# A change to a kernel

A Trainium2 kernel in raw Bass. Each change is traced through the code before it is run; then its result is given, and at the end why.

## The inputs

The reference program's inputs, by name, type and shape:

~~~text
L0_attn_x: float32 [4, 512, 128]
L0_attn_qkv_w: float32 [384, 128]
L0_attn_qkv_b: float32 [384]
L0_attn_proj_w: float32 [128, 128]
L0_attn_proj_b: float32 [128]
L0_attn_rel_emb: float32 [16, 199, 8]
L0_ffn_gate_w: float32 [8, 128]
L0_ffn_w1: float32 [8, 128, 352]
L0_ffn_w2: float32 [8, 352, 128]
L0_ffn_w3: float32 [8, 128, 352]
L0_ffn_sw1: float32 [128, 192]
L0_ffn_sw2: float32 [192, 128]
L0_ffn_sw3: float32 [128, 192]
~~~

## The kernel

This version passes the check below. Parts that the changes do not touch are left out, as marked.

~~~python
from contextlib import ExitStack
import concourse.bass as bass
from concourse import mybir
ALU = mybir.AluOpType
ACT = mybir.ActivationFunctionType
AX = mybir.AxisListType.X
F32 = mybir.dt.float32
F32R = mybir.dt.float32r
BF16 = mybir.dt.bfloat16
P = 128
B, N, D = 4, 512, 128
NT = N // P
E, EH, SH = 8, 352, 192
EPS = 1e-5
H, HD = 16, 8
NJ = H // 4
REACH = 99
NREL = 2 * REACH + 1
RW = NREL + 1
WIN = P + 2 * (REACH + 1)
OFF = P - (REACH + 1)
NEG = -1e8
QW = 232
QL = 32
QP = QL + NREL + QL + 1
ROW = H * QP
QS = P * (ROW + 1)
# ... lines 28 to 31 left out
XC = [SC] + [EC] * E
UNITS = [(x, c) for x in range(E + 1) for c in range(len(XC[x]))]
NU = len(UNITS)
WUP = SH + E * EH
WUP_AT = [0] + [SH + e * EH for e in range(E)]
WUP_PARTS = [(0, SH)] + [(SH + i * 2 * EH, SH + (i + 1) * 2 * EH) for i in range(E // 2)]
SMALL_AT = [0, E, E + 6, E + 6 + NJ, E + 6 + 2 * NJ, E + 6 + 2 * NJ + E * E]
WIDE_AT = [0, NJ * P, 2 * NJ * P] + [2 * NJ * P + i * D for i in range(1, 5)]
# ... lines 40 to 47 stand in the diff
for i in range(NJ):
    SIDE += [("piece", 4 * i + g) for g in range(4)] + [("proj", NJ + i)]
SIDE += [("piece", m) for m in range(4 * NJ, PIECES)]
def merged_order():
    order, k = [], 1
    for u, (xi, c) in enumerate(UNITS):
# ... lines 54 to 65 left out
AHEAD = (17, 20)
def on_scalar(section, m):
    return m % 4 != 0 if section == MERGED else m % 2 == 1
def moved(section, m):
    act = sum(on_scalar(section, k) for k in range(m + 1))
    return (m + 1 - act, act)
def rl_slot(n):
    return (n - (NR - NSLOT)) % NSLOT
# ... lines 74 to 83 stand in the diff
            steps.append(("low", n - 1))
        if 0 <= n - 3 < NT * H:
            steps += [("turn", n - 3), ("exp", n - 3)]
        m = n - 5
        if 0 <= m < NT * H:
            steps.append(("pv", m))
            if m % H == H - 1:
# ... lines 91 to 108 stand in the diff
    def wait(self, eng, b, n):
        at, base = self.start(b)
        eng.wait_ge(self.sem, at + (base + n))
def macaron_kernel(nc, x_d, w1_d, w2_d, w3_d, sw1_d, sw2_d, sw3_d, small_d, wide_d, rel_d, ident_d, out_d,
                   scratch, qk_d, v_d):
    with ExitStack() as ctx:
        def sb(name, shape, dt=F32):
            return ctx.enter_context(nc.sbuf_tensor(name, shape, dt))
        def count(name, *pers):
            return Count(ctx.enter_context(nc.semaphore(name)), *pers)
        def sem(name):
            return ctx.enter_context(nc.semaphore(name))
        bank = ctx.enter_context(nc.psum_tensor("bank", [P, 8, 512], F32))
        w1_hi = sb("w1_hi", [P, WUP], F32R); w1_lo = sb("w1_lo", [P, WUP], F32R)
        w3_hi = sb("w3_hi", [P, WUP], F32R); w3_lo = sb("w3_lo", [P, WUP], F32R)
# ... lines 124 to 128 left out
        wq, wk, wv, wp, bv, bp = (wide[:, c0:c1] for c0, c1 in zip(WIDE_AT, WIDE_AT[1:]))
# ... lines 130 to 132 left out
        ident = sb("ident", [P, P]);
# ... lines 134 to 136 left out
        xn = sb("xn", [P, 2, NT, D]); xnT = sb("xnT", [P, N]); xnT2 = sb("xnT2", [P, N]); xhi = sb("xhi", [P, N], F32R); xlo = sb("xlo", [P, N], F32R)
# ... lines 138 to 142 left out
        qk = sb("qk", [P, 2 * NJ, N], F32R); v = sb("v", [P, NT, H, HD + 1])
        band = sb("band", [P, max(NSLOT * 4 * 2 * QP, 2 * H * WIN)])
        rl = band[:, 0:NSLOT * 4 * 2 * QP].rearrange("p (n g t r) -> p n g t r", n=NSLOT, g=4, t=2)
        w1 = band[:, 0:WUP]; w3 = band[:, WUP:2 * WUP]
        skew = band[:, 0:2 * H * WIN].rearrange("p (a h w) -> p a h w", a=2, h=H)
        sc = sb("sc", [P, 4, 3 * P]); smax = sb("smax", [P, 4])
        pT = sb("pT", [P, 3, 3 * P])
# ... lines 150 to 180 stand in the diff
            return (b[1], 1, 2) if b[0] == MERGED else (0, 1, 1)
        def xt(row, t):
            turn, factor, first = row
            return x[:, bass.ds(turn * (factor * NT) + (first * NT + t), 1), :].rearrange("p a d -> p (a d)")
# ... lines 185 to 193 left out
        def scores_window(qt):
            return (REACH + 1 if qt == 0 else 0), (WIN - (REACH + 1) if qt == NT - 1 else WIN)
# ... lines 196 to 199 left out
        def slot_written(eng, b, k):
            n = SIDE[k][1] // 4
            if n >= NSLOT:
                s_rw[n % NSLOT].wait(eng, b, 32)
                hold(eng)
        def out_of_reach(i, a):
            rows = slice(32 * a, 32 * a + 32)
# ... lines 207 to 213 stand in the diff
                for a in groups:
                    for edge in out_of_reach(i, a):
                        fill(edge, NEG).then_inc(s_band, 1)
        @block.sync
        def _(sp):
# ... lines 219 to 235 left out
            def save(b, last):
# ... lines 237 to 256 left out
                if not last:
                    for i in range(NSLOT):
                        s_rw[i].wait(sp, b, s_rw[i].pers[b[0]])
                        hold(sp)
                    sp.wait_ge(s_qkvw, turn * 32 + 32)
                    hold(sp)
                    sp.sem_inc(s_flushed, 1)
# ... lines 264 to 297 stand in the diff
            nc.gpsimd.memset(mhalf[:], -0.5).then_inc(s_cst, 1)
            pool.wait_ge(s_cst, 1)
            def rsqrt(b, l):
                s_ve.wait(pool, b, l + 1)
                nc.gpsimd.tensor_tensor(rstd[:], ve[:], mhalf[:], ALU.pow).then_inc(s_rstd.sem, 1)
# ... lines 303 to 316 left out
            with pool.Fori(0, B - 1) as turn:
                b = (MERGED, turn)
                rsqrt(b, 0)
# ... lines 320 to 328 stand in the diff
                nc.vector.bn_stats(stats[:, t, :], xt(row, t)).then_inc(s_stats.sem, 1)
                s_stats.wait(dve, b, l * NT + t + 1)
# ... lines 331 to 337 stand in the diff
                    nc.vector.bn_stats(stats[:, t, :], xt(row, t)).then_inc(s_stats.sem, 1)
                s_stats.wait(dve, b, l * NT + NT)
                hold(dve)
# ... lines 341 to 343 left out
            def standardize(b, l, row, to):
                s_rstd.wait(dve, b, l + 1)
                hold(dve)
                for t in range(NT):
                    nc.vector.tensor_scalar(xn[:, to, t, :], xt(row, t), mv[:, t, 0:1],
                                            rstd[:, t:t + 1], ALU.subtract, ALU.mult).then_inc(s_xn.sem, 1)
# ... lines 350 to 356 stand in the diff
                    s_gate.wait(dve, b, 1)
                    nc.vector.tensor_reduce(gmax[:], logits, AX, ALU.max).then_inc(s_gl.sem, 1)
                    s_gl.wait(dve, b, 1)
# ... lines 360 to 400 left out
            def gather(b, xi):
# ... lines 402 to 407 left out
                if xi:
                    s_acc.wait(dve, b, n)
                    hold(dve)
                for t in range(NT):
# ... lines 412 to 418 stand in the diff
                xi, c = UNITS[u]
                hidden(b, u)
                if u == 0 and b[0] == MERGED:
                    standardize(b, 0, side_row(b), 1)
                if (u or b[0] != MERGED) and u < 7:
# ... lines 424 to 433 stand in the diff
                for u in range(NU):
                    unit(b, u)
                gather(b, E - 1)
                gather(b, E)
# ... lines 438 to 476 left out
            def split(b, i):
# ... lines 478 to 480 left out
                keep = part[:, 0:1] if i < NJ else part[:, 3:4]
                nc.vector.scalar_tensor_tensor(qk[:, i, :], hi[:, i % 2, :].bitcast(F32), keep, lo[:, i % 2, :], ALU.mult, ALU.add).then_inc(s_qk.sem, 1)
            def scores(b, n):
                qt, h = divmod(n, H)
                lo_c, hi_c = scores_window(qt)
                s_s.wait(dve, b, n + 1)
                hold(dve)
                if h == 0:
                    s_sk[qt % 2].wait(dve, b, 64 * (qt // 2 + 1))
                    hold(dve)
                if n >= 4:
                    s_t.wait(dve, b, n - 3)
                    hold(dve)
                nc.vector.tensor_tensor_reduce(sc[:, n % 4, OFF + lo_c:OFF + hi_c], bank[:, n % 4, lo_c:hi_c],
                                               skew[:, qt % 2, h, lo_c:hi_c], 1.0, -3e38, ALU.add, ALU.max,
                                               smax[:, n % 4:n % 4 + 1]).then_inc(s_sc.sem, 1)
            def lower(b, n):
                lo_c, hi_c = scores_window(n // H)
                s_sc.wait(dve, b, n + 1)
# ... lines 500 to 506 stand in the diff
                nc.vector.tensor_tensor(on[:, qt % 2], o[:, :, 0:HD], orec[:].unsqueeze(2).broadcast_to([P, H, HD]),
                                        ALU.mult).then_inc(s_on.sem, 1)
            def project(b, qt):
                s_xb.wait(dve, b, NT)
# ... lines 511 to 517 stand in the diff
            dve.wait_ge(s_rp, 16)
            dve.wait_ge(s_g0, 16 * 2)
            nc.vector.tensor_copy(rel_hi[:], rel[:]).then_inc(s_rel, 1)
# ... lines 521 to 542 left out
            for k in range(1, len(SIDE)):
                side(b, k)
                if SIDE[k - 1][0] == "proj":
# ... lines 546 to 574 stand in the diff
            act.dma_start(rel[:], rel_d).then_inc(s_rp, 16)
            for k, (c0, c1) in enumerate(WUP_PARTS):
                if k < 2:
                    act.wait_ge(*((s_wup, 16 * 2) if k else (s_wsh, 16 * 2)))
                for whole, first in ((w1, w1_hi), (w3, w3_hi)):
# ... lines 580 to 587 stand in the diff
                s_h.wait(act, b, u + 1)
                if u >= 2:
                    s_hs.wait(act, b, u - 1)
                nc.scalar.activation(th[0:m, u % 2, :], bank[0:m, h_banks(b[0], u)[0], :], ACT.Tanh, scale=0.5).then_inc(s_th.sem, 1)
                if u == 1:
                    s_gl.wait(act, b, 2)
                    nc.scalar.activation(gp[:], gl[:], ACT.Exp).then_inc(s_gp.sem, 1)
            def ffn(b):
                flip(b)
                for u in range(NU):
                    unit(b, u)
            def side(b, k):
                kind, i = SIDE[k]
                at = bank[:, side_bank(b[0], k), :]
# ... lines 602 to 621 left out
            with act.Fori(0, B - 1) as turn:
                b = (MERGED, turn)
                flip(b)
                for kind, i in ORDER:
                    if kind == "unit":
                        unit(b, i)
                    if kind == "side":
# ... lines 629 to 659 stand in the diff
            mm = nc.tensor.matmul
            def flip(b):
                for t in range(NT):
                    if b[0] != MERGED:
# ... lines 664 to 710 stand in the diff
            def ffn(b):
                flip(b)
                s_xhi.wait(pe, b, 1)
                hold(pe)
# ... lines 715 to 725 stand in the diff
                first, ring = (0, 2) if b[0] == MERGED else (1, 8)
                if k - ring >= first:
                    left_bank(pe, b, k - ring)
                if kind == "gate":
                    gates(b, at)
                if kind == "flip":
                    for t in range(NT):
                        s_xn.wait(pe, b, t + 1)
                        ins = nc.tensor.transpose(bank[:, at, t * P:(t + 1) * P], xn[:, 1, t, :], ident[:])
# ... lines 735 to 760 left out
            with pe.Fori(0, B - 1) as turn:
# ... lines 762 to 765 left out
                for kind, i in ORDER:
                    if kind == "unit":
                        up(b, i)
# ... lines 769 to 840 stand in the diff
    import concourse.bacc as _bacc
    from concourse import mybir as _mybir
    from concourse.bass_utils import run_bass_kernel_spmd as _run
# ... lines 844 to 852 left out
        for at, low in ((0, c % 2), (3, c // 2)):
# ... lines 854 to 861 left out
        "wp": a["attn_proj_w"].T, "bp": _np.tile(a["attn_proj_b"], (P, 1)),
# ... lines 863 to 870 left out
    args = [nc.dram_tensor(f"in_{k}", v.shape, _mybir.dt.from_np(v.dtype), kind="ExternalInput").ap() for k, v in by_name.items()]
    for i, (shape, dtype) in enumerate(_OUTS):
        args.append(nc.dram_tensor(f"out_{i}", shape, _mybir.dt.from_np(_np.dtype(dtype)), kind="ExternalOutput").ap())
    scratch = nc.dram_tensor("scratch", (B * NT * QS,), _mybir.dt.float32, kind="Internal").ap()
    qk = nc.dram_tensor("qk_rows", (B, P, 2 * NJ * N), _mybir.dt.float32, kind="Internal").ap()
# ... lines 876 to 879 left out
~~~

## The check

Each version is built for the chip and then run in the instruction-level simulator with its race detector on. The run must end, and the outputs must be finite and agree with the reference within bounds. A version can fail by a data race, a semaphore race, a deadlock, NaN or inf, wrong values, a read of memory that it has not written, or a refusal by the build. The simulator fills memory that was never written with NaN and refuses most reads of bytes that still belong to an earlier tile.

## Change 1, to the kernel above

~~~diff
--- before.py
+++ after.py
@@ -40,8 +40,8 @@
 H_BANKS = [(0, 2), (1, 3), (6, 7)]
 NSLOT = 5
 QT_CHUNKS = [[t for t in (qt - 1, qt, qt + 1) if 0 <= t < NT] for qt in range(NT)]
-FIRST, MERGED, LAST, ATTEND = range(4)
-TURNS = (1, B - 1, 1, B)
+FIRST, MERGED, LAST, HEADS, BOTH, TAIL = range(6)
+TURNS = (1, B - 1, 1, 1, B - 1, 1)
 PIECES = 8 * NJ
 NR = 2 * NJ
 SIDE = [("gate", 0), ("flip", 0), ("v", 0)] + [("proj", i) for i in range(NJ)]
@@ -74,10 +74,13 @@
 def side_bank(section, k):
     return 7 - k % 2 if section == MERGED else k % 8
 def h_banks(section, u):
+    if section == BOTH:
+        return ((0, 1), (2, 3))[u % 2]
     return H_BANKS[u % 2] if section == MERGED else H_BANKS[u % 3]
-def head_steps():
-    steps = []
+def head_steps(norm_at):
+    turns = []
     for n in range(NT * H + H + 5):
+        steps = []
         if n < NT * H:
             steps += [("dot", n), ("score", n)]
         if 0 <= n - 1 < NT * H:
@@ -91,18 +94,53 @@
                 steps.append(("keep", m // H))
         if m >= H:
             qt = m // H - 1
-            steps += {0: [("back", qt)], 2: [("norm", qt)], 4: [("oT", qt)], 6: [("proj", qt), ("add", qt)], 7: [("stat", qt)]}.get(m % H, [])
-    return steps
-STEPS = head_steps()
-TURNED = [s for s in STEPS if s[0] in ("turn", "back", "oT", "proj")]
-def slot(kind, n):
-    return 4 + TURNED.index((kind, n)) % 3
+            if m % H == 0:
+                steps.append(("back", qt))
+            if m % H == norm_at:
+                steps.append(("norm", qt))
+            steps += {4: [("oT", qt)], 6: [("proj", qt), ("add", qt)], 7: [("stat", qt)]}.get(m % H, [])
+        turns.append([s for s in steps if 0 <= s[1]])
+    return turns
+STEPS = {HEADS: head_steps(2), BOTH: head_steps(0)}
+TURNED = [s for turn in STEPS[HEADS] for s in turn if s[0] in ("turn", "back", "oT", "proj")]
+def both_order():
+    turn = iter(range(len(STEPS[BOTH])))
+    order = []
+    def heads(times=1):
+        order.extend(("heads", next(turn, None)) for _ in range(times))
+    heads(4)
+    order.append(("flip", 0))
+    heads(2)
+    for u, (xi, c) in enumerate(UNITS):
+        for half in range(2):
+            order.append(("up", (u, half)))
+            heads()
+        if xi and c:
+            for t in (2 * c - 2, 2 * c - 1):
+                order.append(("down", (xi - 1, t)))
+                heads()
+    for t in range(NT):
+        order.append(("down", (E, t)))
+        heads()
+    assert next(turn, None) is None
+    return order
+BOTH_ORDER = both_order()
+def slot(section, kind, n):
+    return 6 if section == BOTH else 4 + TURNED.index((kind, n)) % 3
+def dot_bank(section, n):
+    return 5 if section == BOTH else n % 4
+def y_bank(section, xi):
+    return 4 if section == BOTH else 4 + xi % 2
+def gate_bank(section):
+    return 4 if section == BOTH else 7
+def flip_bank(section):
+    return 3 if section == BOTH else 6
 class Count:
     def __init__(self, sem, *pers):
         self.sem, self.pers = sem, pers
     def start(self, b):
         k, turn = b
-        return turn * self.pers[k] if k in (MERGED, ATTEND) else 0, sum(t * p for t, p in zip(TURNS[:k], self.pers[:k]))
+        return turn * self.pers[k] if k in (MERGED, BOTH) else 0, sum(t * p for t, p in zip(TURNS[:k], self.pers[:k]))
     def wait_before(self, eng, b):
         at, base = self.start(b)
         eng.wait_ge(self.sem, at + base)
@@ -150,31 +188,40 @@
         oT = sb("oT", [P, N]); orec = sb("orec", [P, H]); on = sb("on", [P, 2, H, HD]); onT = sb("onT", [P, 2, P]); xb = sb("xb", [P, NT, D])
         s_g0 = sem("s_g0"); s_wsh = sem("s_wsh"); s_w = sem("s_w"); s_rp = sem("s_rp"); s_x0 = sem("s_x0"); s_edge = sem("s_edge"); s_wup = sem("s_wup"); s_wdown = sem("s_wdown"); s_whi = sem("s_whi"); s_wlo = sem("s_wlo"); s_x = sem("s_x"); s_cst = sem("s_cst"); s_fill = sem("s_fill"); s_rel = sem("s_rel")
         paced = sem("paced")
-        s_stats = count("s_stats", 2 * NT, 2 * NT, NT, NT); s_mv = count("s_mv", 2 * NT, 2 * NT, NT, NT)
-        s_ve = count("s_ve", 2, 2, 1, 1); s_rstd = count("s_rstd", 2, 2, 1, 1); s_xn = count("s_xn", 2 * NT, 2 * NT, NT, NT)
-        s_tr = count("s_tr", 1, 1, 0, 1); s_xnT = count("s_xnT", 1, 1, 0, 1); s_xhi = count("s_xhi", 1, 1, 0, 1)
-        s_xlo = count("s_xlo", 1, 1, 0, 1); s_tr2 = count("s_tr2", 0, 1, 1, 0); s_xnT2 = count("s_xnT2", 0, 1, 1, 0)
-        s_gate = count("s_gate", 1, 1, 0, 1); s_gl = count("s_gl", 2, 2, 0, 2); s_gp = count("s_gp", 1, 1, 0, 1)
-        s_gv = count("s_gv", 8, 8, 0, 8); s_comb = count("s_comb", 1, 1, 0, 1)
-        s_h, s_th, s_hs, s_g = (count(name, NU, NU, 0, NU) for name in ("s_h", "s_th", "s_hs", "s_g"))
-        s_y = count("s_y", E + 1, E + 1, 0, E + 1); s_acc = count("s_acc", E + 1, E + 1, 0, E + 1)
-        s_v = count("s_v", 0, 1, 1, 0); s_vb = count("s_vb", 0, 1, 1, 0)
-        s_p, s_hi, s_lo, s_qk = (count(name, 0, 2 * NJ, 2 * NJ, 0) for name in ("s_p", "s_hi", "s_lo", "s_qk"))
-        s_r = count("s_r", 0, PIECES, PIECES, 0)
-        s_rl = [count(f"s_rl{i}", 0, moved(MERGED, PIECES - 1)[i], moved(LAST, PIECES - 1)[i], 0) for i in range(2)]
-        s_rw = [count(f"s_rw{i}", 0, *[32 * len(range(i, NR, NSLOT))] * 2, 0) for i in range(NSLOT)]
+        def in_ffn(name, n):
+            return count(name, n, n, 0, 0, n, n)
+        def in_side(name, n):
+            return count(name, 0, n, n, 0, 0, 0)
+        def in_heads(name, n):
+            return count(name, 0, 0, 0, n, n, 0)
+        s_stats = count("s_stats", 2 * NT, 2 * NT, NT, NT, NT, 0); s_mv = count("s_mv", 2 * NT, 2 * NT, NT, NT, NT, 0)
+        s_ve = count("s_ve", 2, 2, 1, 0, 1, 1); s_rstd = count("s_rstd", 2, 2, 1, 0, 1, 1)
+        s_xn = count("s_xn", 2 * NT, 2 * NT, NT, 0, NT, NT)
+        s_tr, s_xnT, s_xhi, s_xlo = (in_ffn(name, 1) for name in ("s_tr", "s_xnT", "s_xhi", "s_xlo"))
+        s_tr2 = in_side("s_tr2", 1); s_xnT2 = in_side("s_xnT2", 1)
+        s_gate = in_ffn("s_gate", 1); s_gl = in_ffn("s_gl", 2); s_gp = in_ffn("s_gp", 1); s_gv = in_ffn("s_gv", 8)
+        s_comb = in_ffn("s_comb", 1)
+        s_h, s_th, s_hs, s_g = (in_ffn(name, NU) for name in ("s_h", "s_th", "s_hs", "s_g"))
+        s_y = in_ffn("s_y", E + 1); s_acc = in_ffn("s_acc", E + 1)
+        s_v = in_side("s_v", 1); s_vb = in_side("s_vb", 1)
+        s_p, s_hi, s_lo, s_qk = (in_side(name, 2 * NJ) for name in ("s_p", "s_hi", "s_lo", "s_qk"))
+        s_r = in_side("s_r", PIECES)
+        s_rl = [count(f"s_rl{i}", 0, moved(MERGED, PIECES - 1)[i], moved(LAST, PIECES - 1)[i], 0, 0, 0) for i in range(2)]
+        s_rw = [in_side(f"s_rw{i}", 32 * len(range(i, NR, NSLOT))) for i in range(NSLOT)]
         s_qkvw = sem("s_qkvw"); s_flushed = sem("s_flushed"); s_band = sem("s_band")
-        s_tile = [count(f"s_tile{i}", 0, 0, 0, 32) for i in range(NT)]
-        s_sk = [count(f"s_sk{i}", 0, 0, 0, 64 * NT // 2) for i in range(2)]
-        s_s, s_sc, s_low, s_t, s_pT, s_pv = (count(name, 0, 0, 0, NT * H) for name in ("s_s", "s_sc", "s_low", "s_t", "s_pT", "s_pv"))
+        s_tile = [in_heads(f"s_tile{i}", 32) for i in range(NT)]
+        s_sk = [in_heads(f"s_sk{i}", 64 * NT // 2) for i in range(2)]
+        s_s, s_sc, s_low, s_t, s_pT, s_pv = (in_heads(name, NT * H) for name in ("s_s", "s_sc", "s_low", "s_t", "s_pT", "s_pv"))
         s_orec, s_on, s_xb, s_ot, s_onT, s_y2, s_x2, s_keep, s_back = (
-            count(name, 0, 0, 0, NT) for name in ("s_orec", "s_on", "s_xb", "s_ot", "s_onT", "s_y2", "s_x2", "s_keep", "s_back"))
+            in_heads(name, NT) for name in ("s_orec", "s_on", "s_xb", "s_ot", "s_onT", "s_y2", "s_x2", "s_keep", "s_back"))
         s_out = sem("s_out")
         block = ctx.enter_context(nc.Block())
         def hold(eng):
             eng.sem_inc(paced, 1)
         def ffn_row(b):
-            return {FIRST: (0, 1, 0), MERGED: (b[1], 1, 1), ATTEND: (b[1], -1, B - 1)}[b[0]]
+            return {FIRST: (0, 1, 0), MERGED: (b[1], 1, 1), BOTH: (b[1], -1, B - 1), TAIL: (0, 1, 0)}[b[0]]
+        def head_row(b):
+            return (b[1], -1, B - 2) if b[0] == BOTH else (0, 1, B - 1)
         def side_row(b):
             return (b[1], 1, 0) if b[0] == MERGED else (0, 1, B - 1)
         def row_ahead(b):
@@ -207,7 +254,7 @@
             return [skew[rows, i, :, c0:c1] for c0, c1 in ((0, 32 * a), (32 * a + QW, WIN)) if c0 < c1]
         def left_band(eng, i):
             for n in (range(NR - NSLOT, NR - 2), range(NR - 2, NR))[i]:
-                s_rw[n % NSLOT].wait(eng, (ATTEND, 0), 0)
+                s_rw[n % NSLOT].wait(eng, (HEADS, 0), 0)
         def fill_band(eng, fill, groups):
             for i in range(2):
                 left_band(eng, i)
@@ -264,34 +311,54 @@
             with sp.Fori(0, B - 1) as turn:
                 save((MERGED, turn), False)
             save((LAST, 0), True)
-            def load(b, last):
-                row = b[1] * -1 + (B - 1)
-                for qt in range(NT):
-                    if qt < 2:
-                        left_band(sp, qt)
-                    else:
-                        s_sc.wait(sp, b, (qt - 1) * H)
+            def load_skew(row, qt):
+                turn, factor, first = row
+                for a in range(4):
+                    src = bass.AP(scratch.tensor, scratch.offset + turn * (factor * NT * QS) + ((first * NT + qt) * QS + 32 * a * (ROW + 1) + QL - 1),
+                                  [[ROW, 32], [QP, H], [1, QW]])
+                    sp.dma_start(skew[32 * a:32 * a + 32, qt % 2, :, 32 * a:32 * a + QW], src).then_inc(s_sk[qt % 2].sem, 16)
+            def load_tile(row, t):
+                turn, factor, first = row
+                at = bass.ds(turn * factor + first, 1)
+                sp.dma_start(qk[:, :, t * P:(t + 1) * P].bitcast(F32),
+                             qk_d[at].rearrange("a p (j n) -> (a p) j n", n=N)[:, :, t * P:(t + 1) * P]).then_inc(s_tile[t].sem, 16)
+                sp.dma_start(v[:, t].rearrange("p h d -> p (h d)"),
+                             v_d[at].rearrange("a p (t f) -> (a p) t f", t=NT)[:, t, :]).then_inc(s_tile[t].sem, 16)
+            def feed(b, last):
+                row = head_row(b)
+                after = (row[0], row[1], row[2] - 1)
+                for qt in (2, 3):
+                    s_sc.wait(sp, b, (qt - 1) * H)
+                    hold(sp)
+                    load_skew(row, qt)
+                if not last:
+                    for t in range(NT - 1):
+                        s_pv.wait(sp, b, (t + 2) * H)
                         hold(sp)
-                    for a in range(4):
-                        src = bass.AP(scratch.tensor, scratch.offset + row * (NT * QS) + (qt * QS + 32 * a * (ROW + 1) + QL - 1),
-                                      [[ROW, 32], [QP, H], [1, QW]])
-                        sp.dma_start(skew[32 * a:32 * a + 32, qt % 2, :, 32 * a:32 * a + QW], src).then_inc(s_sk[qt % 2].sem, 16)
-                s_tr.wait(sp, b, 1)
+                        load_tile(after, t)
+                        if t < 2:
+                            s_sc.wait(sp, b, (t + 3) * H)
+                            hold(sp)
+                            load_skew(after, t)
+                    load_tile(after, NT - 1)
+            def put(b):
+                s_acc.wait(sp, b, E + 1)
                 hold(sp)
-                if not last:
-                    row = b[1] * -1 + (B - 2)
-                    for t in range(NT):
-                        sp.dma_start(qk[:, :, t * P:(t + 1) * P].bitcast(F32),
-                                     qk_d[bass.ds(row, 1)].rearrange("a p (j n) -> (a p) j n", n=N)[:, :, t * P:(t + 1) * P])\
-                            .then_inc(s_tile[t].sem, 16)
-                        sp.dma_start(v[:, t].rearrange("p h d -> p (h d)"),
-                                     v_d[bass.ds(row, 1)].rearrange("a p (t f) -> (a p) t f", t=NT)[:, t, :])\
-                            .then_inc(s_tile[t].sem, 16)
+                turn, factor, first = ffn_row(b)
+                sp.dma_start(out_d[bass.ds(turn * factor + first, 1)].rearrange("a (t p) d -> p (a t) d", p=P),
+                             x[:, bass.ds(turn * (factor * NT) + first * NT, NT), :]).then_inc(s_out, 16)
             for t in range(NT):
                 sp.sem_inc(s_tile[t].sem, 32)
-            with sp.Fori(0, B - 1) as turn:
-                load((ATTEND, turn), False)
-            load((ATTEND, B - 1), True)
+            for qt in range(2):
+                left_band(sp, qt)
+                load_skew(head_row((HEADS, 0)), qt)
+            feed((HEADS, 0), False)
+            with sp.Fori(0, B - 2) as turn:
+                feed((BOTH, turn), False)
+                put((BOTH, turn))
+            feed((BOTH, B - 2), True)
+            put((BOTH, B - 2))
+            put((TAIL, 0))
             sp.wait_ge(s_out, 16 * B)
         @block.gpsimd
         def _(pool):
@@ -320,9 +387,9 @@
                 rsqrt(b, 1)
             rsqrt((LAST, 0), 0)
             fill_band(pool, nc.gpsimd.memset, (2, 3))
-            with pool.Fori(0, B) as turn:
-                b = (ATTEND, turn)
-                rsqrt(b, 0)
+            with pool.Fori(0, B - 1) as turn:
+                rsqrt((BOTH, turn), 0)
+            rsqrt((TAIL, 0), 0)
         @block.vector
         def _(dve):
             def tile_statistics(b, l, row, t):
@@ -331,7 +398,10 @@
                 hold(dve)
                 nc.vector.bn_aggr(mv[:, t, :], stats[:, t, :]).then_inc(s_mv.sem, 1)
             def variances(b, l):
-                s_mv.wait(dve, b, l * NT + NT)
+                if b[0] in (BOTH, TAIL):
+                    s_mv.wait_before(dve, b)
+                else:
+                    s_mv.wait(dve, b, l * NT + NT)
                 nc.vector.tensor_scalar(ve[:], mv[:, :, 1], EPS, None, ALU.add).then_inc(s_ve.sem, 1)
             def statistics(b, l, row):
                 for t in range(NT):
@@ -350,7 +420,7 @@
             def gating(b, stage):
                 def done(n):
                     s_gv.wait(dve, b, n)
-                logits = bank[:, 7, 0:NT * E].rearrange("p (t e) -> p t e", e=E)
+                logits = bank[:, gate_bank(b[0]), 0:NT * E].rearrange("p (t e) -> p t e", e=E)
                 other = gp[:].unsqueeze(2).broadcast_to([P, NT, E, E])
                 own = gp[:].unsqueeze(3).broadcast_to([P, NT, E, E])
                 if stage == 0:
@@ -412,7 +482,7 @@
                     w = comb[:, t, xi - 1:xi] if xi else 0.25
                     before = acc[:, t, :] if xi else xt(ffn_row(b), t)
                     after = acc[:, t, :] if xi < E else xt(ffn_row(b), t)
-                    ins = nc.vector.scalar_tensor_tensor(after, bank[:, 4 + xi % 2, t * D:(t + 1) * D], w, before,
+                    ins = nc.vector.scalar_tensor_tensor(after, bank[:, y_bank(b[0], xi), t * D:(t + 1) * D], w, before,
                                                          ALU.mult, ALU.add)
                 ins.then_inc(s_acc.sem, 1)
             def unit(b, u):
@@ -424,10 +494,10 @@
                     gating(b, u)
                 if c == 0 and xi >= 2:
                     gather(b, xi - 2)
-                if b[0] != ATTEND and u == AHEAD[0]:
+                if b[0] != TAIL and u == AHEAD[0]:
                     dve.wait_ge(s_x, 16 * (B - 1))
                     statistics(b, 1, row_ahead(b))
-                if b[0] != ATTEND and u == AHEAD[1]:
+                if b[0] != TAIL and u == AHEAD[1]:
                     standardize(b, 1, row_ahead(b), 0)
             def ffn(b):
                 low_part(b)
@@ -500,7 +570,7 @@
                 nc.vector.tensor_scalar(sc[:, n % 4, OFF + lo_c:OFF + hi_c], sc[:, n % 4, OFF + lo_c:OFF + hi_c],
                                         smax[:, n % 4:n % 4 + 1], None, ALU.subtract).then_inc(s_low.sem, 1)
             def normalize(b, qt):
-                o = bank[:, slot("back", qt), :].rearrange("p (h d) -> p h d", h=H)
+                o = bank[:, slot(b[0], "back", qt), :].rearrange("p (h d) -> p h d", h=H)
                 s_back.wait(dve, b, qt + 1)
                 nc.vector.reciprocal(orec[:], o[:, :, HD]).then_inc(s_orec.sem, 1)
                 s_orec.wait(dve, b, qt + 1)
@@ -511,7 +581,7 @@
                 hold(dve)
                 s_y2.wait(dve, b, qt + 1)
                 hold(dve)
-                nc.vector.tensor_tensor(xt(ffn_row(b), qt), bank[:, slot("proj", qt), 0:D],
+                nc.vector.tensor_tensor(xt(head_row(b), qt), bank[:, slot(b[0], "proj", qt), 0:D],
                                         xb[:, qt, :], ALU.add).then_inc(s_x2.sem, 1)
             nc.vector.memset(v[:], 1.0).then_inc(s_fill, 1)
             nc.vector.memset(sc[:], NEG).then_inc(s_fill, 1)
@@ -546,29 +616,55 @@
                     split(b, SIDE[k - 1][1])
             fill_band(dve, nc.vector.memset, (0, 1))
             dve.wait_ge(s_band, sum(len(out_of_reach(i, a)) for i in range(2) for a in range(4)))
-            with dve.Fori(0, B) as turn:
-                b = (ATTEND, turn)
-                for kind, n in STEPS:
-                    if kind == "score":
-                        scores(b, n)
-                    if kind == "score" and n == 4:
-                        s_acc.wait_before(dve, b)
-                        hold(dve)
+            def heads(b, kind, n):
+                if kind == "score":
+                    scores(b, n)
+                    if n == 4:
                         for t in range(NT):
-                            nc.vector.tensor_tensor(xb[:, t, :], xt(ffn_row(b), t), bp[:], ALU.add).then_inc(s_xb.sem, 1)
-                    if kind == "stat":
-                        s_x2.wait(dve, b, n + 1)
-                        hold(dve)
-                        tile_statistics(b, 0, ffn_row(b), n)
-                    if kind == "low":
-                        lower(b, n)
-                    if kind == "norm":
-                        normalize(b, n)
-                    if kind == "add":
-                        project(b, n)
+                            nc.vector.tensor_tensor(xb[:, t, :], xt(head_row(b), t), bp[:], ALU.add).then_inc(s_xb.sem, 1)
+                if kind == "low":
+                    lower(b, n)
+                if kind == "norm":
+                    normalize(b, n)
+                if kind == "add":
+                    project(b, n)
+                if kind == "stat":
+                    s_x2.wait(dve, b, n + 1)
+                    hold(dve)
+                    tile_statistics(b, 0, head_row(b), n)
+            for turn in STEPS[HEADS]:
+                for kind, n in turn:
+                    heads((HEADS, 0), kind, n)
+            with dve.Fori(0, B - 1) as turn:
+                b = (BOTH, turn)
                 variances(b, 0)
-                standardize(b, 0, ffn_row(b), 0)
-                ffn(b)
+                waiting = []
+                for kind, i in BOTH_ORDER:
+                    if kind == "flip":
+                        waiting.append((low_part,))
+                    if kind == "up" and i[1] == 0 and 1 <= i[0] <= 7:
+                        waiting.append((gating, i[0] - 1))
+                    if kind == "up" and i[1] == 1:
+                        waiting.append((hidden, i[0]))
+                    if kind == "down" and i[1] == NT - 1:
+                        waiting.append((gather, i[0]))
+                    if kind == "heads":
+                        steps = STEPS[BOTH][i] if i is not None else []
+                        for step in steps:
+                            if step[0] in ("score", "low"):
+                                heads(b, *step)
+                        for what, *which in waiting:
+                            what(b, *which)
+                        waiting = []
+                        for step in steps:
+                            if step[0] not in ("score", "low"):
+                                heads(b, *step)
+                        if i == 1:
+                            standardize(b, 0, ffn_row(b), 0)
+            b = (TAIL, 0)
+            variances(b, 0)
+            standardize(b, 0, ffn_row(b), 0)
+            ffn(b)
         @block.scalar
         def _(act):
             act.dma_start(small[:], small_d).then_inc(s_g0, 16)
@@ -580,8 +676,8 @@
                     nc.scalar.copy(first[:, c0:c1], whole[:, c0:c1]).then_inc(s_whi, 1)
             def flip(b):
                 s_tr.wait(act, b, 1)
-                nc.scalar.copy(xhi[:], bank[:, 6, :]).then_inc(s_xhi.sem, 1)
-                nc.scalar.copy(xnT[:], bank[:, 6, :]).then_inc(s_xnT.sem, 1)
+                nc.scalar.copy(xhi[:], bank[:, flip_bank(b[0]), :]).then_inc(s_xhi.sem, 1)
+                nc.scalar.copy(xnT[:], bank[:, flip_bank(b[0]), :]).then_inc(s_xnT.sem, 1)
             def unit(b, u):
                 xi, c = UNITS[u]
                 m = XC[xi][c][1]
@@ -629,31 +725,37 @@
                         side(b, i)
             for k in range(1, len(SIDE)):
                 side((LAST, 0), k)
-            with act.Fori(0, B) as turn:
-                b = (ATTEND, turn)
-                for kind, n in STEPS:
-                    if kind == "exp":
-                        qt = n // H
-                        w = len(QT_CHUNKS[qt]) * P
-                        s_t.wait(act, b, n + 1)
-                        if n >= 3:
-                            s_pv.wait(act, b, n - 2)
-                        nc.scalar.activation(pT[:, n % 3, 0:w], bank[:, slot("turn", n), 0:w], ACT.Exp).then_inc(s_pT.sem, 1)
-                    if kind == "keep":
-                        s_pv.wait(act, b, (n + 1) * H)
-                        if n >= 1:
-                            s_back.wait(act, b, n)
-                        nc.scalar.copy(oT[:], bank[:, 7, :]).then_inc(s_keep.sem, 1)
-                    if kind == "oT":
-                        s_ot.wait(act, b, n + 1)
-                        if n >= 2:
-                            s_y2.wait(act, b, n - 1)
-                        nc.scalar.copy(onT[:, n % 2, :], bank[:, slot("oT", n), 0:P]).then_inc(s_onT.sem, 1)
-                ffn(b)
-                s_acc.wait(act, b, E + 1)
-                hold(act)
-                act.dma_start(out_d[bass.ds(turn * -1 + (B - 1), 1)].rearrange("a (t p) d -> p (a t) d", p=P),
-                             x[:, bass.ds(turn * -NT + (B - 1) * NT, NT), :]).then_inc(s_out, 16)
+            def heads(b, kind, n):
+                if kind == "exp":
+                    w = len(QT_CHUNKS[n // H]) * P
+                    s_t.wait(act, b, n + 1)
+                    if n >= 3:
+                        s_pv.wait(act, b, n - 2)
+                    nc.scalar.activation(pT[:, n % 3, 0:w], bank[:, slot(b[0], "turn", n), 0:w], ACT.Exp).then_inc(s_pT.sem, 1)
+                if kind == "keep":
+                    s_pv.wait(act, b, (n + 1) * H)
+                    if n >= 1:
+                        s_back.wait(act, b, n)
+                    nc.scalar.copy(oT[:], bank[:, 7, :]).then_inc(s_keep.sem, 1)
+                if kind == "oT":
+                    s_ot.wait(act, b, n + 1)
+                    if n >= 2:
+                        s_y2.wait(act, b, n - 1)
+                    nc.scalar.copy(onT[:, n % 2, :], bank[:, slot(b[0], "oT", n), 0:P]).then_inc(s_onT.sem, 1)
+            for turn in STEPS[HEADS]:
+                for kind, n in turn:
+                    heads((HEADS, 0), kind, n)
+            with act.Fori(0, B - 1) as turn:
+                b = (BOTH, turn)
+                for kind, i in BOTH_ORDER:
+                    if kind == "flip":
+                        flip(b)
+                    if kind == "up" and i[1] == 1:
+                        unit(b, i[0])
+                    if kind == "heads" and i is not None:
+                        for step in STEPS[BOTH][i]:
+                            heads(b, *step)
+            ffn((TAIL, 0))
         @block.tensor
         def _(pe):
             pe.wait_ge(s_g0, 16 * 2)
@@ -664,47 +766,56 @@
                         s_xn.wait(pe, b, t + 1)
                     elif t == 0:
                         s_xn.wait_before(pe, b)
-                    ins = nc.tensor.transpose(bank[:, 6, t * P:(t + 1) * P], xn[:, 0, t, :], ident[:])
+                    ins = nc.tensor.transpose(bank[:, flip_bank(b[0]), t * P:(t + 1) * P], xn[:, 0, t, :], ident[:])
                 ins.then_inc(s_tr.sem, 1)
-            def up(b, u):
+            def up(b, u, halves=(0, 1)):
                 xi, c = UNITS[u]
                 r, m = XC[xi][c]
                 cols = slice(WUP_AT[xi] + r, WUP_AT[xi] + r + m)
-                lag = 2 if b[0] == MERGED else 3
-                if u >= lag:
-                    s_g.wait(pe, b, u - lag + 1)
-                if u == 2 and b[0] != MERGED:
-                    s_gl.wait(pe, b, 2)
-                if xi == 0 and c == 0:
-                    pe.wait_ge(s_wlo, 2)
-                if xi % 2 and c == 0:
-                    pe.wait_ge(s_wlo, xi + 3)
-                if xi == 1 and c == 0:
-                    pe.wait_ge(s_wdown, 16 * 5)
-                for at, hi_w, lo_w in zip(h_banks(b[0], u), (w1_hi, w3_hi), (w1_lo, w3_lo)):
+                if 0 in halves:
+                    lag = 2 if b[0] in (MERGED, BOTH) else 3
+                    if u >= lag:
+                        s_g.wait(pe, b, u - lag + 1)
+                    if u == 2 and lag == 3:
+                        s_gl.wait(pe, b, 2)
+                    if xi == 0 and c == 0:
+                        pe.wait_ge(s_wlo, 2)
+                    if xi % 2 and c == 0:
+                        pe.wait_ge(s_wlo, xi + 3)
+                    if xi == 1 and c == 0:
+                        pe.wait_ge(s_wdown, 16 * 5)
+                for half in halves:
+                    at, hi_w, lo_w = h_banks(b[0], u)[half], (w1_hi, w3_hi)[half], (w1_lo, w3_lo)[half]
                     mm(bank[0:m, at, :], hi_w[:, cols], xhi[:], start=True, stop=False)
                     mm(bank[0:m, at, :], lo_w[:, cols], xhi[:], start=False, stop=False)
-                    if u == 0:
+                    if u == 0 and half == 0:
                         s_xlo.wait(pe, b, 1)
                     ins = mm(bank[0:m, at, :], hi_w[:, cols], xlo[:], start=False, stop=True)
-                ins.then_inc(s_h.sem, 1)
-            def down(b, xi, half):
-                tiles = range(half * NT // 2, (half + 1) * NT // 2)
+                    if half == 1:
+                        ins.then_inc(s_h.sem, 1)
+            def down(b, xi, tiles):
                 if 0 in tiles:
                     s_g.wait(pe, b, sum(len(XC[i]) for i in range(xi + 1)))
-                    if xi >= 2:
+                    if b[0] == BOTH:
+                        if xi:
+                            s_acc.wait(pe, b, xi)
+                        else:
+                            s_gl.wait(pe, b, 2)
+                    elif xi >= 2:
                         s_acc.wait(pe, b, xi - 1)
-                    elif xi == 0 and b[0] == MERGED:
+                    elif xi == 0 and b[0] != FIRST:
                         s_acc.wait_before(pe, b)
                 for t in tiles:
                     for c, (r, m) in enumerate(XC[xi]):
                         w = w2[0:m, xi - 1, c, :] if xi else sw2[0:m, c, :]
-                        ins = mm(bank[:, 4 + xi % 2, t * D:(t + 1) * D], gT[0:m, xi % 2, c, t * P:(t + 1) * P], w,
+                        ins = mm(bank[:, y_bank(b[0], xi), t * D:(t + 1) * D], gT[0:m, xi % 2, c, t * P:(t + 1) * P], w,
                                  start=(c == 0), stop=(c == len(XC[xi]) - 1))
                 if NT - 1 in tiles:
                     ins.then_inc(s_y.sem, 1)
             def gates(b, at):
                 s_xnT.wait(pe, b, 1)
+                if b[0] == BOTH:
+                    s_acc.wait_before(pe, b)
                 for t in range(NT):
                     ins = mm(bank[:, at, t * E:(t + 1) * E], xnT[:, t * P:(t + 1) * P], gate[:], start=True, stop=True)
                 ins.then_inc(s_gate.sem, 1)
@@ -715,11 +826,10 @@
                 for u, (xi, c) in enumerate(UNITS):
                     up(b, u)
                     if u == 0:
-                        gates(b, 7)
+                        gates(b, gate_bank(b[0]))
                     if xi and c:
-                        down(b, xi - 1, c - 1)
-                down(b, E, 0)
-                down(b, E, 1)
+                        down(b, xi - 1, range(2 * c - 2, 2 * c))
+                down(b, E, range(NT))
             def side(b, k):
                 kind, i = SIDE[k]
                 at = side_bank(b[0], k)
@@ -769,72 +879,95 @@
                     if kind == "side":
                         side(b, i)
                     if kind == "down":
-                        down(b, *i)
+                        xi, half = i
+                        down(b, xi, range(2 * half, 2 * half + 2))
                 drain(b)
             for k in range(1, len(SIDE)):
                 side((LAST, 0), k)
             drain((LAST, 0))
-            with pe.Fori(0, B) as turn:
-                b = (ATTEND, turn)
-                def free_slot(kind, n):
-                    i = TURNED.index((kind, n))
-                    if i >= 3:
-                        was, m = TURNED[i - 3]
-                        {"turn": s_pT, "back": s_on, "oT": s_onT, "proj": s_x2}[was].wait(pe, b, m + 1)
-                for kind, n in STEPS:
-                    qt, h = divmod(n, H)
-                    if kind == "dot":
-                        j, g = divmod(h, 4)
-                        r = slice(32 * g, 32 * g + 32)
-                        lo_c, hi_c = scores_window(qt)
-                        k0 = qt * P - (REACH + 1)
-                        if n >= 4:
-                            s_sc.wait(pe, b, n - 3)
-                        if h == 0:
-                            for t in QT_CHUNKS[qt]:
-                                s_tile[t].wait(pe, b, 32)
-                                hold(pe)
-                        ins = mm(bank[:, n % 4, lo_c:hi_c], qk[r, j, qt * P:(qt + 1) * P], qk[r, NJ + j, k0 + lo_c:k0 + hi_c],
-                                 start=True, stop=True)
-                        ins.then_inc(s_s.sem, 1)
-                    if kind == "turn":
-                        tiles = QT_CHUNKS[qt]
-                        first = tiles[0] - qt + 1
-                        out = bank[:, slot("turn", n), 0:len(tiles) * P]
-                        free_slot("turn", n)
-                        s_low.wait(pe, b, n + 1)
-                        for i in range(len(tiles)):
-                            ins = nc.tensor.transpose(out[:, i * P:(i + 1) * P], sc[:, n % 4, (first + i) * P:(first + i + 1) * P],
-                                                      ident[:])
-                        ins.then_inc(s_t.sem, 1)
-                    if kind == "pv":
-                        if h == 0 and qt:
-                            s_keep.wait(pe, b, qt)
-                        s_pT.wait(pe, b, n + 1)
-                        tiles = QT_CHUNKS[qt]
-                        j, g = divmod(h, 4)
-                        for i, kt in enumerate(tiles):
-                            ins = mm(bank[32 * g:32 * g + HD + 1, 7, j * P:(j + 1) * P], v[:, kt, h, :],
-                                     pT[:, n % 3, i * P:(i + 1) * P], start=(i == 0), stop=(i == len(tiles) - 1))
-                        ins.then_inc(s_pv.sem, 1)
-                    if kind == "back":
-                        s_keep.wait(pe, b, n + 1)
-                        free_slot("back", n)
-                        for j in range(NJ):
-                            ins = nc.tensor.transpose(bank[:, slot("back", n), j * P:(j + 1) * P], oT[:, j * P:(j + 1) * P], ident[:])
-                        ins.then_inc(s_back.sem, 1)
-                    if kind == "oT":
-                        s_on.wait(pe, b, n + 1)
-                        free_slot("oT", n)
-                        nc.tensor.transpose(bank[:, slot("oT", n), 0:P], on[:, n % 2].rearrange("p h d -> p (h d)"),
-                                            ident[:]).then_inc(s_ot.sem, 1)
-                    if kind == "proj":
-                        s_onT.wait(pe, b, n + 1)
-                        free_slot("proj", n)
-                        mm(bank[:, slot("proj", n), 0:D], onT[:, n % 2, :], wp[:], start=True,
-                           stop=True).then_inc(s_y2.sem, 1)
-                s_x2.wait(pe, b, NT)
-                ffn(b)
+            def free_slot(b, kind, n):
+                ring = 1 if b[0] == BOTH else 3
+                i = TURNED.index((kind, n))
+                if i >= ring:
+                    was, m = TURNED[i - ring]
+                    {"turn": s_pT, "back": s_on, "oT": s_onT, "proj": s_x2}[was].wait(pe, b, m + 1)
+            def heads(b, kind, n):
+                qt, h = divmod(n, H)
+                if kind == "dot":
+                    j, g = divmod(h, 4)
+                    r = slice(32 * g, 32 * g + 32)
+                    lo_c, hi_c = scores_window(qt)
+                    k0 = qt * P - (REACH + 1)
+                    ring = 1 if b[0] == BOTH else 4
+                    if n >= ring:
+                        s_sc.wait(pe, b, n - ring + 1)
+                    elif b[0] == BOTH:
+                        s_x2.wait_before(pe, b)
+                    if h == 0:
+                        for t in QT_CHUNKS[qt]:
+                            s_tile[t].wait(pe, b, 32)
+                            hold(pe)
+                    ins = mm(bank[:, dot_bank(b[0], n), lo_c:hi_c], qk[r, j, qt * P:(qt + 1) * P], qk[r, NJ + j, k0 + lo_c:k0 + hi_c],
+                             start=True, stop=True)
+                    ins.then_inc(s_s.sem, 1)
+                if kind == "turn":
+                    tiles = QT_CHUNKS[qt]
+                    first = tiles[0] - qt + 1
+                    out = bank[:, slot(b[0], "turn", n), 0:len(tiles) * P]
+                    free_slot(b, "turn", n)
+                    s_low.wait(pe, b, n + 1)
+                    for i in range(len(tiles)):
+                        ins = nc.tensor.transpose(out[:, i * P:(i + 1) * P], sc[:, n % 4, (first + i) * P:(first + i + 1) * P],
+                                                  ident[:])
+                    ins.then_inc(s_t.sem, 1)
+                if kind == "pv":
+                    if h == 0 and qt:
+                        s_keep.wait(pe, b, qt)
+                    s_pT.wait(pe, b, n + 1)
+                    tiles = QT_CHUNKS[qt]
+                    j, g = divmod(h, 4)
+                    for i, kt in enumerate(tiles):
+                        ins = mm(bank[32 * g:32 * g + HD + 1, 7, j * P:(j + 1) * P], v[:, kt, h, :],
+                                 pT[:, n % 3, i * P:(i + 1) * P], start=(i == 0), stop=(i == len(tiles) - 1))
+                    ins.then_inc(s_pv.sem, 1)
+                if kind == "back":
+                    s_keep.wait(pe, b, n + 1)
+                    free_slot(b, "back", n)
+                    for j in range(NJ):
+                        ins = nc.tensor.transpose(bank[:, slot(b[0], "back", n), j * P:(j + 1) * P], oT[:, j * P:(j + 1) * P], ident[:])
+                    ins.then_inc(s_back.sem, 1)
+                if kind == "oT":
+                    s_on.wait(pe, b, n + 1)
+                    free_slot(b, "oT", n)
+                    nc.tensor.transpose(bank[:, slot(b[0], "oT", n), 0:P], on[:, n % 2].rearrange("p h d -> p (h d)"),
+                                        ident[:]).then_inc(s_ot.sem, 1)
+                if kind == "proj":
+                    s_onT.wait(pe, b, n + 1)
+                    free_slot(b, "proj", n)
+                    mm(bank[:, slot(b[0], "proj", n), 0:D], onT[:, n % 2, :], wp[:], start=True,
+                       stop=True).then_inc(s_y2.sem, 1)
+            for turn in STEPS[HEADS]:
+                for kind, n in turn:
+                    heads((HEADS, 0), kind, n)
+            with pe.Fori(0, B - 1) as turn:
+                b = (BOTH, turn)
+                for kind, i in BOTH_ORDER:
+                    if kind == "flip":
+                        flip(b)
+                    if kind == "up":
+                        u, half = i
+                        if u == 0 and half == 0:
+                            s_xhi.wait(pe, b, 1)
+                            hold(pe)
+                        up(b, u, (half,))
+                        if u == 0 and half == 1:
+                            gates(b, gate_bank(BOTH))
+                    if kind == "down":
+                        down(b, i[0], (i[1],))
+                    if kind == "heads" and i is not None:
+                        for step in STEPS[BOTH][i]:
+                            heads(b, *step)
+            ffn((TAIL, 0))
 _OUTS = [((B, N, D), "float32")]
 def kernel(**inputs):
     import numpy as _np
~~~

### Trace

1. Hunks in order.
- Sections: ATTEND becomes HEADS, BOTH, TAIL; TURNS becomes (1,3,1,1,3,1).
- `h_banks` gives (0,1),(2,3) in BOTH. `head_steps(norm_at)` returns turns. New: `both_order`, and the banks dot 5, slot 6, y and gate 4, flip 3.
- `Count.start` multiplies for BOTH. All `pers` lists get six entries. `head_row` is added.
- Sync: `load_skew`, `load_tile`, `feed`, and `put`, which takes the output DMA from scalar.
- Pool: rsqrt for BOTH and TAIL.
- Vector: `wait_before` in `variances`, banks in gating and `gather`, the `heads` function, a `waiting` list.
- Scalar: banks, `heads`, `unit` interleaved.
- Tensor: `up` by halves, `down` by tiles, `gates` wait, `free_slot` ring 1, `heads`.

2. Does the order use up every turn? Turns: 64+16+5 = 85. Units: 2 for the shared part, 3 for each of 8 experts, 26. Heads calls: 4+2+52, then 16·2 = 32, then 4, so 94. The assert holds and the last nine are None. The last turn has m = 79, so qt runs 0..3. The order ends with a heads entry, so the last `waiting` item, gather(8), is executed.

3. Rows. HEADS attends row 3. BOTH turn 0,1,2 attends rows 2,1,0 and runs the FFN on rows 3,2,1. TAIL runs row 0. `put` runs three times for BOTH and once for TAIL, and `sp.wait_ge(s_out, 16 * B)` wants 64 = 4·16. Closed.

4. Counts. s_mv gets NT in HEADS and NT per BOTH turn from "stat". `s_mv.wait_before` in BOTH turn k asks base+4k, with base including the HEADS four: all statistics of the row. TAIL asks three BOTH turns' worth more. s_ve and s_rstd: 0 in HEADS, 1 per BOTH, 1 in TAIL, matching pool. s_xn: NT in BOTH and TAIL. The `AHEAD` branches sit in `unit`, which BOTH never calls, and TAIL is excluded.

5. Tiles. The sync engine adds 32 per s_tile; HEADS waits 32. `feed` of HEADS loads row 2, giving 64 for BOTH turn 0, whose wait is 32+0+32 = 64. Feed of BOTH turns 0 and 1 loads rows 1 and 0; the last loads none. Could the load overwrite qk or v in use? Tile t is read by qt t-1..t+1, and `s_pv.wait(sp, b, (t + 2) * H)` means all pv through qt = t+1 are complete, and the dots before them. For t=2 it is 64, and tile 3 follows it. The last tensor wait on s_tile[t] is at qt = t+1, before those pv, so no wait meets a later section's increments.

6. Skew. Slot 0 holds qt 0 and 2, slot 1 holds 1 and 3. qt 2 loads after s_sc 16, qt 3 after 32; the next row's 0 after s_sc 48, its 1 after 64. Each release matches the last reader of the slot. Increments: 64 per load, 128 per slot per section; `64 * (qt // 2 + 1)` in BOTH turn 0 is 192 for qt 0. Each new group is issued after a score that waited for the former group, so no two groups share the semaphore in flight. The fills touch only the edges, the DMA only the middle.

7. Is bank 5 free at BOTH dot 0? `s_x2.wait_before(pe, b)` waits for the last project of the former section. On the vector queue that follows every score, and the last turned slots are consumed before it: exp 63 precedes pv 63, norm 3 precedes oT 3, onT 3 precedes proj 3. So banks 0-6 are clear of head readers. Later dots wait `s_sc` n, the single-bank rule.

8. Bank 6, ring 1. Heads n: turn n-3 waits the consumer of the previous entry of TURNED. At m%16 = 0 back follows turn, whose consumer exp is in the same scalar step. The next turn waits s_on, which needs norm. With `norm_at` 0 norm runs in the same vector turn, so no cycle; with 2 there would have been one. The oT and proj consumers (scalar copy, vector add) are also in the same turn. norm is not in TURNED, so the HEADS list serves both.

9. FFN banks in BOTH. Flip writes bank 3. Turn 0: score 63 has read it. Later turns: down(8) waited s_g 26, so hidden 25 is done. Up(1) half 1 rewrites bank 3; `gates` waited s_xnT just before, after both scalar copies. `low_part` has its body left out; it is untouched by the diff, so its operands cannot be checked here. Its name and the paired xhi/xnT copies fit an SBUF source.

10. Bank 4. Gates wait s_acc of all former turns, so gather(8) has read it. down(0) waits `s_gl` 2, after both logits reads. down(xi) waits s_acc xi, i.e. gather(xi-1). One bank is therefore enough.

11. Do these waits close a cycle? Vector runs score, low, then waiting items, then norm/add/stat. Flip needs standardize, done after heads 1; tensor reaches flip after heads 3. low_part runs in vector heads 4; tensor needs xlo after heads 5. Up(u,0) waits hidden(u-2), executed in the heads after up(u-2,1). down(0,0) comes after u=3, hidden(1) is earlier. Last: up(25,1), heads with hidden 25; down(7,3), heads with gather 7; down(8,0) needs s_g 26 and s_acc 8, both already executed. Gating stages 0..6 are queued at u = 1..7; stage 0 gives s_gl before scalar unit 1 needs it. gather(1) is queued after down(1,3) at u=7, behind stage 6, so comb is issued. No cycle.

12. Scalar waits: exp n needs pv n-3, issued two turns earlier by tensor. For n<3 in a new section, keep 3 has waited all 64 pv. oT's first write after a section: back 3 precedes s_ot 4, which scalar waited. onT in the next section is written after s_ot 1, and the Trainium skill's tensor page states that matmuls complete in program order, so proj 3 of the former section has finished reading. gT, xhi and xlo are protected likewise through s_y and s_tr.

13. Was the removed `s_acc.wait_before(dve, b)` before xb needed? The vector page warns that same-engine read-after-write needs a semaphore. Row 3 in HEADS was written by the last MERGED gather. LAST already standardizes `side_row`, row 3, and its lines are partly left out; that read had to be ordered on the same gather in the passing version, long before. In BOTH, rows 2..0 are older still. xt(ffn_row) written by project is covered by the `s_x2` wait in stat. xb's rewrite follows `variances`, which waited for the last statistics, after the last project.

14. TAIL. Flip in bank 6 waits s_xn, which follows project's read. Bank 7 was kept before back 3. down(0) in bank 4 has `s_acc.wait_before`, since TAIL is not FIRST. Bank 5's last dot was scored. up(2) in banks 6,7 waits `s_gl` 2. The ring is three again, lag 3.

15. Weighing: the riskiest new access is the single-bank ring of slot 6, shared by turn, back, oT and proj, closed by `free_slot` with ring 1 and norm in its own turn. Next is bank 4, closed by the s_acc and s_gl waits. What remains open are left-out bodies (`low_part`, `hidden`, `gather` head) that the diff does not touch. The forecast is that the version passes.

Verdict before the run: it passes the check (chance of passing: 86 in 100).

### Result

The version failed with a data race.

~~~text
PsumBankConflict: PSUM bank conflict (core 0): DVE READ(bank) and the earlier PE WRITE(bank) both use PSUM bank 3, partitions 0-31, and nothing orders them: the earlier instruction is PE instruction #1810 and engine DVE is only synchronized with PE instructions through #1804.
Prior Instruction I-6457 :  PE Matmult wait:S[s_xn]>=R[PE_tmp_6454] out=[dt.float32@bank_set+1920:[[4096, 128], [1, 128]]] in=[dt.float32@ident_set:[[128, 128], [1, 128]], dt.float32@xn_set+384:[[1024, 128], [1, 128]]] start_tensor_calc=True stop_tensor_calc=True is_transpose=True tile_size=(128, 128) tile_position=(0, 0)  update:S[s_tr]++1
Current Instruction I-2148 : DVE TENSOR_TENSOR_REDUCE_ADD_MAX out=[dt.float32@sc_set+1280:[[1536, 128], [1, 228]], dt.float32@smax_set+3:[[4, 128], [1, 1]]] in=[dt.float32@bank_set+1636:[[4096, 128], [1, 228]], dt.float32@band_set+1084:[[10560, 128], [1, 228]], -300000000000000000000000000000000000000, 1] isa_opcode=174 verify=True op_name=TENSOR_TENSOR_REDUCE_ADD_MAX rd1_en=True subdim=0 shape=CustomDveShape.TTSS imm2=0.0 row=1 perf_max=0 stateful=False 
~~~

## Trying a fix

The earlier instruction is the fourth `flip` transpose: `bank_set+1920` is 3·512 + 384, bank 3, with input `xn_set+384`. The current one is the reduction of `scores` for n = 3: `smax_set+3`, `sc_set+1280` = 3·384 + 128, and input `bank_set+1636` = 3·512 + 100. In BOTH, `dot_bank` sends every dot to bank 5 and `flip_bank` gives bank 3 to the FFN, but the vector engine still reads `bank[:, n % 4, lo_c:hi_c]`. Its `s_s` wait covers the dot, not the flip that follows. The change moved the tensor engine's bank and left this reader behind, so scores for n = 0 to 2 also read the wrong banks. The reader must use `dot_bank`; another flip bank or a wait would leave wrong scores. The `n % 4` of `sc` and `smax` stays right.

~~~diff
--- before.py
+++ after.py
@@ -562,5 +562,5 @@
                     s_t.wait(dve, b, n - 3)
                     hold(dve)
-                nc.vector.tensor_tensor_reduce(sc[:, n % 4, OFF + lo_c:OFF + hi_c], bank[:, n % 4, lo_c:hi_c],
+                nc.vector.tensor_tensor_reduce(sc[:, n % 4, OFF + lo_c:OFF + hi_c], bank[:, dot_bank(b[0], n), lo_c:hi_c],
                                                skew[:, qt % 2, h, lo_c:hi_c], 1.0, -3e38, ALU.add, ALU.max,
                                                smax[:, n % 4:n % 4 + 1]).then_inc(s_sc.sem, 1)
~~~

Writer and reader now use one function. In BOTH the score reads bank 5, ordered by `s_s`, and the next dot waits for `s_sc`, so the flip in bank 3 meets no score. HEADS keeps its four banks. No count or space changes. The other printed bank readers already take their section's bank. The remaining risk is a second fault hidden by the first, above all in the left-out bodies of `low_part` and `hidden`, which may name a fixed bank. Chance of passing: 86 in 100.

The patched version passed the check.

The pass confirms that the score's bank operand was the fault; the patched version was not run on a chip. The patch cures it: the score reads the bank that its dot wrote. It adds no wait and gives up no overlap or part of the change. The wrong reads were not limited to n = 0 to 3: `n % 4` is never 5, so every score in BOTH read a wrong bank. The forecast only named the left-out bodies as a risk.

## Why change 1 failed

The rule comes from the message and the Trainium skill's PSUM page: a TensorE write and a VectorE read of one bank and quadrant must be ordered. Before the change, `dot` and `scores` both used `n % 4`, and in ATTEND the FFN of a row began only after `s_x2.wait(pe, b, NT)`. HEADS stays safe because `dot_bank` gives `n % 4` there too.

A chip would give wrong results too (not run). That page says such a collision raises an error and mostly returns wrong data. Even without overlap, banks 0 to 3 do not hold these scores.

The trace in hindsight. Step 7 went wrong. It moved to bank 5 with "Later dots wait `s_sc` n, the single-bank rule" and took it that the score which raises `s_sc` reads bank 5. The reader's operand was never quoted. `scores` is printed in the kernel, and no hunk of change 1 replaces its bank operand. Setting that line beside `dot_bank` would have shown the mismatch at the first score in BOTH, which reads bank 0 while dot 0 wrote bank 5. The patched version changes that operand alone.

Step 9 failed with it. For bank 3 it said "score 63 has read it" and then considered only FFN users. Running BOTH with the printed operand puts score 3 in bank 3, next to flip. It also puts later scores in banks 0 to 3 beside the writes of `up`. Step 14 repeats the assumption with "Bank 5's last dot was scored": in this version no score reads bank 5, and score 63 reads bank 3.

Step 12 has a slip without effect here: exp n stands in turn n + 3 and pv n-3 in turn n + 2, so that pv is issued one turn earlier, not two. Step 15 ranked slot 6 and bank 4 as riskiest and left bank 5 out. The counts of turns, semaphores and loads in steps 2 to 6 hold on a recount.

To carry over. When a change moves a producer to a new PSUM bank through a helper, quote the bank expression of every consumer, those the diff leaves untouched included, and evaluate both for the same section and index. A semaphore count that matches does not show that both sides name the same bank.
